# A change to a kernel

A Trainium2 kernel in raw Bass. Each change is traced through the code before it is run; then its result is given, and at the end why.

## The inputs

From the reference program:

~~~python
kernel_name = 'mk_prb_d2_jaxref_r8_3f05f6'
~~~

The reference program's inputs, by name, type and shape:

~~~text
L0_attn_x: float32 [2, 512, 256]
L0_attn_Wq: float32 [128, 256]
L0_attn_Wk: float32 [128, 256]
L0_attn_Wv: float32 [256, 256]
L0_attn_Wo: float32 [256, 256]
L0_ffn_gate_w: float32 [64, 256]
L0_ffn_w1: float32 [64, 176, 256]
L0_ffn_w2: float32 [64, 256, 176]
L0_ffn_w3: float32 [64, 176, 256]
L0_ffn_sw1: float32 [352, 256]
L0_ffn_sw2: float32 [256, 352]
L0_ffn_sw3: float32 [352, 256]
L1_attn_time_maa_k: float32 [1, 1, 256]
L1_attn_time_maa_v: float32 [1, 1, 256]
L1_attn_time_maa_r: float32 [1, 1, 256]
L1_attn_time_maa_g: float32 [1, 1, 256]
L1_attn_time_decay: float32 [32, 1]
L1_attn_time_faaaa: float32 [32, 1]
L1_attn_Wr: float32 [256, 256]
L1_attn_Wk: float32 [256, 256]
L1_attn_Wv: float32 [256, 256]
L1_attn_Wg: float32 [256, 256]
L1_attn_Wo: float32 [256, 256]
L1_attn_gamma: float32 [256]
L1_attn_beta: float32 [256]
L1_ffn_w_fc: float32 [640, 256]
L1_ffn_w_proj: float32 [256, 640]
~~~

## The kernel

This version passes the check below. Parts that the changes do not touch are left out, as marked.

~~~python
import numpy as np
import concourse.bass as bass
from concourse import mybir
from contextlib import ExitStack
F32 = mybir.dt.float32
BF16 = mybir.dt.bfloat16
I32 = mybir.dt.int32
U32 = mybir.dt.uint32
ALU = mybir.AluOpType
ACT = mybir.ActivationFunctionType
AX = mybir.AxisListType.X
P = 128
B, S, D = 2, 512, 256
N = B * S
NT = N // P
TPB = NT // B
DC = D // P
LN_EPS = 1e-5
H0, TOPK, DV = 128, 32, 2
Q4 = P // TOPK
HG = H0 // Q4
PARTS = 3
ROWS = PARTS * PARTS * 2 * Q4
COLS = 1 + 2 * DV
E, INTER, KSEL, CAP = 64, 176, 6, 128
SHARED = 2 * INTER
IC = INTER // 2
SROWS = [128, 128, SHARED - 256]
TAB = D + E
PAD = N + CAP
H1, HN = 32, 8
HH = P // HN
KROWS = PARTS * PARTS * HN
GN_EPS = 1e-5 * 144
FF = 640
FC = FF // P
CONST = {}
for _name, _n in (("ident", P), ("pdist", P), ("steps", P), ("heads", P), ("tokinv", NT), ("vrow", 4), ("slot", 1),
                  ("jdec", 1)):
    CONST[_name] = (sum(n for _, n in CONST.values()), _n)
NCONST = sum(n for _, n in CONST.values())
def constants():
    p = np.arange(P)[:, None]
# ... lines 44 to 55 left out
def block_kernel(nc, x, consts, w_qk, w_v, w_gate, w_sh13, w_sh2, w_o0, w_13, w_2, maa, td_row, td_col, u_row,
# ... lines 57 to 59 left out
    tok_tab = nc.dram_tensor("tok_tab", (PAD, TAB), F32, kind="Internal").ap()
    val_tab = nc.dram_tensor("val_tab", (N * H0, DV), F32, kind="Internal").ap()
    q_dram = nc.dram_tensor("q_dram", (PARTS, 2 * Q4, B, HG, S), BF16, kind="Internal").ap()
    k_dram = nc.dram_tensor("k_dram", (PARTS, 2, B, H0, TOPK), BF16, kind="Internal").ap()
    routed = [nc.dram_tensor(f"routed{i}", (PAD, D), F32, kind="Internal").ap() for i in range(2)]
    kr_dram = nc.dram_tensor("kr_dram", (2, NT, 2, PARTS, HN, HH, P), BF16, kind="Internal").ap()
    ctx = ExitStack()
    with ctx:
        def sb(name, shape, dt=F32):
            return ctx.enter_context(nc.sbuf_tensor(name, shape, dt))
        def sem(name):
            return ctx.enter_context(nc.semaphore(name))
        xs = sb("xs", [P, NT, D])
        xn = sb("xn", [P, NT, TAB])
# ... lines 74 to 83 left out
        gst = sb("gst", [P, 3, TPB * H1])
        nat_tmp = sb("nat_tmp", [P, 2, E])
        def const(name):
            at, n = CONST[name]
            return cst[:, at:at + n]
        ident = const("ident")
        BIGW = 44000
        big = sb("big", [P, BIGW])
        used = [0]
        def carve(words, rows=P, at=None):
            start = used[0] if at is None else at
            if at is None:
                used[0] += words
            assert start + words <= BIGW, (start, words)
            return big[0:rows, start:start + words]
        def v3(ap, a, n):
            return ap.rearrange("p (a n) -> p a n", a=a)
# ... lines 101 to 184 left out
        gnt = carve(TPB * D, at=den_at)
# ... lines 186 to 191 left out
        dif = v3(carve(DC * N, at=vpr_at), DC, N)
        sc_at = used[0]
        carve(16 * N)
        def parts_at(at):
            return carve(PARTS * N, at=at).bitcast(BF16).rearrange("p (a f n) -> p a f n", a=PARTS, f=2)
        kparts, rparts = parts_at(sc_at), parts_at(sc_at + 3 * N)
        hf = v3(carve(FC * N, at=sc_at + 8 * N), FC, N)
        rrest = v3(carve(2 * N, at=sc_at + 13 * N), 2, N)
        def stacked(at):
            return carve(H1 * P // 2, KROWS, at=at).bitcast(BF16).rearrange("p (h n) -> p h n", h=H1)
        ksr = [tuple(stacked(sc_at + at * N) for at in pair) for pair in ((6, 13), (8, 10), (0, 2))]
        rw = v3(carve(2 * N), 2, N)
        kn = v3(carve(NT * D), NT, D)
        vn_at = used[0]
        vn = v3(carve(NT * D), NT, D)
        gn_at = used[0]
        gn = v3(carve(NT * D), NT, D)
        krest = v3(carve(2 * N, at=vn_at), 2, N)
        kwhole = v3(carve(2 * N, at=gn_at), 2, N)
        wmask = carve(H1 * P).rearrange("p (h n) -> p h n", h=H1)
        assert used[0] <= moe_at, (used[0], moe_at)
        PS = [ctx.enter_context(nc.psum_tensor(f"ps{i}", [P, 512], F32)) for i in range(8)]
# ... lines 214 to 297 left out
        s_wm1 = sem("decay_tables_exp")
        s_wmc = sem("decay_mask_causal")
# ... lines 300 to 303 left out
        s_kTp = sem("k1T_in_psum")
        s_k0 = sem("k1_first_parts")
        s_k1 = sem("k1_second_parts")
        s_kf = sem("k1T_whole_copied")
        s_kparts = sem("k1_parts_ready")
        s_r0 = sem("r1_first_parts")
        s_r1 = sem("r1_second_parts")
        s_rparts = sem("r1_parts_ready")
        s_krst = sem("kr1_parts_stored")
        s_krl = [sem(f"kr1_stacked{i}") for i in range(3)]
        s_knp = sem("k1_nat_in_psum")
        s_kn = sem("k1_nat_scaled")
        s_ffd = sem("ff_down_in_psum")
        s_x2 = sem("x2_ready")
        s_rTp = sem("r1T_in_psum")
        s_rw = sem("r1_decayed")
        s_v1p = sem("v1_in_psum")
        s_v1 = sem("v1_copied")
        s_gp = sem("g1_in_psum")
# ... lines 323 to 327 left out
        s_yTp = sem("yT_in_psum")
        s_yT = sem("yT_copied")
        s_kvp = sem("kv_in_psum")
        s_st = sem("state_ready")
        s_ynp = sem("y_nat_in_psum")
        s_yn = sem("y_nat_copied")
        s_gv = sem("group_var_ready")
        s_gs = sem("group_std_ready")
        s_gbh = sem("gamma_beta_halved")
        s_gm = sem("group_scaled")
        s_zs = sem("z_steps")
        s_z = sem("z_ready")
        s_zTp = sem("zT_in_psum")
        s_zT = sem("zT_copied")
        s_op = sem("out_in_psum")
        s_o = sem("out_ready")
        s_out = sem("out_stored")
        s_dve = sem("vector_chain")
        NPAIR = 3 * B
        NG = B * 8
        LAST = NG - 1
        x1_at = [(), (), (0,), (1, 2, 3)]
        oT_at = [(), (0, 1, 2), (3, 4, 5), (6, 7)]
        SLOTS = 4
        KR_DMAS = PARTS + PARTS * PARTS
        UNITS = B * TPB * 2
        block = ctx.enter_context(nc.Block())
        @block.sync
        def _(sp):
# ... lines 357 to 379 left out
            def weights(u, group):
                sp.dma_start(w13r[u].rearrange("p c n -> p (c n)").unsqueeze(1), w13_v[u, :, group, :])\
                  .then_inc(s_wm[u], 16)
                sp.dma_start(w2r[u].rearrange("p c n -> p (c n)").unsqueeze(1), w2_v[u, :, group, :])\
                  .then_inc(s_wm[u], 16)
            w13_v = w_13.rearrange("(g u) p c n -> u p g (c n)", u=SLOTS)
            w2_v = w_2.rearrange("(g u) p c n -> u p g (c n)", u=SLOTS)
            sp.wait_ge(s_gate, 1)
            sp.dma_start(tok_tab[0:N, :].rearrange("(t p) d -> p t d", p=P), xn[:, :, :]).then_inc(s_tab, 16)
            sp.wait_ge(s_dk, 1)
            for b in range(B):
# ... lines 391 to 408 left out
            def q_rows(group):
                for a in range(PARTS):
                    for ap in range(PARTS):
                        first = (a * PARTS + ap) * 2 * Q4
                        sp.dma_start(qx[first:first + 2 * Q4, :, :].rearrange("r c n -> r (c n)").unsqueeze(1),
                                     q_v[a, :, group, :]).then_inc(s_qxl, 16)
            sp.wait_ge(s_qst, 16 * 2 * PARTS * Q4)
            q_rows(slice(0, 1))
            sp.wait_ge(s_qmp, 2)
# ... lines 418 to 421 left out
            def next_weights(g, u, group):
                sp.wait_ge(s_yp, g * SLOTS + (u - SLOTS + 1))
                weights(u, group)
# ... lines 425 to 443 left out
            sp.dma_start(gb[:, 1, :], beta.partition_broadcast(P)).then_inc(s_gb, 16)
            for which, parts, ready in ((0, kparts, s_kparts), (1, rparts, s_rparts)):
                sp.wait_ge(ready, 1)
                for f in range(2):
                    for a in range(PARTS):
                        sp.dma_start(kr_dram[which, :, f, a, :, :, :].rearrange("t c h n -> (c h) t n"),
                                     parts[:, a, f, :].rearrange("p (t n) -> p t n", t=NT)).then_inc(s_krst, 16)
            sp.wait_ge(s_krst, 16 * 4 * PARTS)
            for t in range(NT):
                if t == 0:
                    sp.wait_ge(s_kn, 1)
                if t >= 3:
                    sp.wait_ge(s_a1p, 8 * (t - 2))
                k_rows, r_rows = ksr[t % 3]
                kv, rv = (kr_dram[which, t].rearrange("f a c h n -> a c f (h n)") for which in range(2))
                for a in range(PARTS):
                    rows = slice(a * PARTS * HN, (a + 1) * PARTS * HN)
                    sp.dma_start(k_rows[rows].rearrange("r (f h) n -> r f (h n)", f=2),
                                 kv.rearrange("a c f n -> (a c) f n")).then_inc(s_krl[t % 3], 16)
                    for ap in range(PARTS):
                        row = (a * PARTS + ap) * HN
# ... lines 465 to 471 left out
        def _(pool):
            nc.gpsimd.memset(zero, 0.0).then_inc(s_fill, 1)
            nc.gpsimd.memset(sk_all, 0.0).then_inc(s_fill, 1)
            nc.gpsimd.memset(vps, 0.0).then_inc(s_fill, 1)
            nc.gpsimd.memset(ones[:, :], 1.0)
            nc.gpsimd.memset(rsm[:, 2, :], -0.5).then_inc(s_fill, 1)
            pool.wait_ge(s_fill, 4)
            for h4 in range(Q4):
                last = nc.gpsimd.memset(vps[32 * h4:32 * h4 + 32, :, COLS * h4:COLS * h4 + 1], 1.0)
            last.then_inc(s_fill, 1)
            pool.wait_ge(s_fill, 5)
            for i in range(2):
                nc.gpsimd.dma_start(routed[i].rearrange("(r p) d -> p r d", p=P),
                                    zero[:, 0:D].rearrange("p (a d) -> p a d", a=1).broadcast_to([P, PAD // P, D]))\
                  .then_inc(s_sc[i], 16)
            def rsqrt(n, half):
                t = slice(half * TPB, (half + 1) * TPB)
                pool.wait_ge(s_var, B * n + half + 1)
                nc.gpsimd.tensor_tensor(rstd[:, 1, t], rstd[:, 0, t], rsm[:, 2, t], ALU.pow).then_inc(s_rstd, 1)
            for half in range(B):
                rsqrt(0, half)
            def value_gather(n):
                group, rest = divmod(n, 8)
                if n == NV // B:
                    pool.wait_ge(s_vidx, 2)
                side, c = divmod(rest, 4)
                b, g4 = divmod(group, 8)
                col = (2 * b + side) * HG + 4 * g4 + c
                nc.gpsimd.indirect_dma_start(vals[:, group, side, c, :], None, val_tab,
                                             bass.IndirectOffsetOnAxis(ap=vidxT[:, col:col + 1], axis=0))\
                  .then_inc(s_vg if n >= 8 else s_vg0, 16)
            def token_gather(e):
                if e >= SLOTS:
                    pool.wait_ge(s_y, e - SLOTS + 2)
                nc.gpsimd.indirect_dma_start(xe[:, e % SLOTS, :], None, tok_tab,
                                             bass.IndirectOffsetOnAxis(ap=sidx[:, e:e + 1], axis=0))\
                  .then_inc(s_xe[e % SLOTS], 16)
            def routed_add(e):
                pool.wait_ge(s_y, e + 2)
                pool.wait_ge(s_sc[e % 2], 16 * (1 + e // 2))
                nc.gpsimd.indirect_dma_start(routed[e % 2], bass.IndirectOffsetOnAxis(ap=sidx[:, e:e + 1], axis=0),
                                             ye[:, e % 2, :], None, compute_op=ALU.add)\
                  .then_inc(s_sc[e % 2], 16)
            NV = B * 2 * HG
            FIRST, SECOND = 47, 64
            pool.wait_ge(s_vidx, 1)
            pool.wait_ge(s_vtab, 16)
            done = 0
            while done < FIRST:
                value_gather(done)
                done += 1
            pool.wait_ge(s_sidx, 1)
            pool.wait_ge(s_tab, 32)
            for e in range(SLOTS):
                token_gather(e)
# ... lines 527 to 534 left out
                    if done < NV:
                        value_gather(done)
                        done += 1
            assert done == NV
            for half in range(B):
                rsqrt(1, half)
            pool.wait_ge(s_wm1, 1)
            nc.gpsimd.affine_select(out=wmask, in_=wmask, compare_op=ALU.is_ge, fill=0.0, base=-1,
                                    pattern=[[0, H1], [1, P]], channel_multiplier=-1).then_inc(s_wmc, 1)
            pool.wait_ge(s_mix, 4)
            pool.wait_ge(s_v1, NT)
            nc.gpsimd.memset(vpr, 0.0).then_inc(s_vd, 1)
            pool.wait_ge(s_vd, 1)
            def gated(t):
                z = xn[:, t, 0:D]
                if t == 0:
                    pool.wait_ge(s_gbh, 1)
                    pool.wait_ge(s_g, NT)
                pool.wait_ge(s_gm, t + 1)
                nc.gpsimd.tensor_tensor(z, z, gb[:, 0, :], ALU.mult).then_inc(s_zs, 1)
                pool.wait_ge(s_zs, 2 * t + 1)
                nc.gpsimd.tensor_tensor(z, z, gb[:, 1, :], ALU.add).then_inc(s_zs, 1)
                pool.wait_ge(s_zs, 2 * t + 2)
                nc.gpsimd.tensor_tensor(z, z, gn[:, t, :], ALU.mult).then_inc(s_z, 1)
            for t in range(NT):
                if t >= 2:
                    pool.wait_ge(s_yTp, 2 * (t - 1))
                dst = vpr[:, t % 2, :, :].rearrange("p g (a c) -> p g a c", a=4)[:, :, :, 0:HN]
                nc.gpsimd.tensor_copy(dst, vn[:, t, :].rearrange("p (g a c) -> p g a c", g=8, a=4)).then_inc(s_vd, 1)
                if t >= 4:
                    gated(t - 4)
            for t in range(NT - 4, NT):
                gated(t)
        @block.scalar
        def _(act):
            def xnT_copies(base, tiles=range(NT)):
                for t in tiles:
                    act.wait_ge(s_xnTp, base + t + 1)
                    nc.scalar.activation(xnT[:, :, t * P:(t + 1) * P],
                                         PS[t % 2][:, 0:D].rearrange("p (c n) -> p c n", c=DC), ACT.Copy)\
                      .then_inc(s_xnT, 1)
            for b in range(B):
# ... lines 577 to 605 left out
            def shared_tanh(i):
                rows = SROWS[i // B]
                act.wait_ge(s_shp, i + 1)
                if i == 3:
                    act.wait_ge(s_vtab, 16)
                if i < 3:
                    nc.scalar.activation(sh1[0:rows, i, :], PS[2 * i][0:rows, :], ACT.Copy)
                    nc.scalar.activation(hs[0:rows, i // B, (i % B) * S:(i % B + 1) * S], PS[2 * i + 1][0:rows, :],
                                         ACT.Copy)
                nc.scalar.activation((sga, sgb)[i // 3][0:rows, i % 3, :], PS[2 * (i % 3)][0:rows, :], ACT.Tanh,
                                     scale=0.5).then_inc(s_sht, 1)
# ... lines 617 to 622 left out
            def tokens_in(e, u):
                act.wait_ge(s_xeTp, e + 1)
                nc.scalar.activation(xeT[:, u % 2, :, :], PS[0][:, 0:D].rearrange("p (c n) -> p c n", c=DC),
                                     ACT.Copy).then_inc(s_xeT, 1)
            def tanh(e, u):
                act.wait_ge(s_hp, e + 1)
                nc.scalar.activation(th[:, u % 2, :], PS[1][:, 0:INTER], ACT.Tanh, scale=0.5).then_inc(s_th, 1)
            def scale_out(e, u, free, gate):
                act.wait_ge(s_yp, e + 1)
                act.wait_ge(s_sc[u % 2], free)
                nc.scalar.activation(ye[:, u % 2, :], PS[3][:, 0:D], ACT.Copy, scale=gate).then_inc(s_y, 1)
            def exps(g, u):
                for c in (2 * u, 2 * u + 1):
                    act.wait_ge(s_lp, g * 4 + (c + 1))
                    nc.scalar.activation(ex[:, c, :], PS[4 + c % 2][:, :], ACT.Exp).then_inc(s_ex, 1)
# ... lines 638 to 664 left out
            def oT_copy(t):
                act.wait_ge(s_oTp, t + 1)
                nc.scalar.activation(oT[:, :, t * P:(t + 1) * P],
                                     PS[6 + t % 2][:, 0:D].rearrange("p (c n) -> p c n", c=DC),
                                     ACT.Copy).then_inc(s_oT, 1)
# ... lines 670 to 717 left out
            for t in range(NT):
                act.wait_ge(s_gp, t + 1)
                if t == 0:
                    act.wait_ge(s_knp, NT)
                nc.scalar.activation(gn[:, t, :], PS[t % 4][:, 0:D], ACT.Tanh, scale=0.5).then_inc(s_gt, 1)
            def group_std(t):
                act.wait_ge(s_gv, t + 1)
                g = [gst[:, k, (t % 4) * H1:(t % 4 + 1) * H1] for k in range(2)]
                nc.scalar.activation(g[1], g[0], ACT.Sqrt).then_inc(s_gs, 1)
            for t in range(NT):
                for f in range(2):
                    u = 2 * t + f
                    act.wait_ge(s_yTp, u + 1)
                    if t >= 1 and f == 0:
                        act.wait_ge(s_ynp, t)
                    nc.scalar.activation(yTs[:, f, 0:P], PS[4 + u % 2][:, 0:P], ACT.Copy).then_inc(s_yT, 1)
                    if t >= 2 and f == 0:
                        group_std(t - 2)
                act.wait_ge(s_ynp, t + 1)
                nc.scalar.activation(xn[:, t, 0:D], PS[7][:, 0:D], ACT.Copy).then_inc(s_yn, 1)
            group_std(NT - 2)
            for t in range(NT):
                if t == 4:
                    group_std(NT - 1)
                act.wait_ge(s_zTp, t + 1)
                nc.scalar.activation(xnT[:, :, t * P:(t + 1) * P], PS[t % 2][:, 0:D].rearrange("p (c n) -> p c n", c=DC),
                                     ACT.Copy).then_inc(s_zT, 1)
        @block.vector
        def _(dve):
            steps = [0]
            def note(ins):
                steps[0] += 1
                ins.then_inc(s_dve, 1)
            def settle():
                dve.wait_ge(s_dve, steps[0])
            def link(ins):
                note(ins)
                settle()
            def wide(ap, *shape):
                return ap.broadcast_to([P, *shape])
            def tiles_of(half):
                return range(half * TPB, (half + 1) * TPB)
            def ln_stats(half):
                for t in tiles_of(half):
                    note(nc.vector.bn_stats(stats[:, t, :], xs[:, t, :]))
                settle()
                ln_aggregate(half)
            def ln_aggregate(half):
                for t in tiles_of(half):
                    note(nc.vector.bn_aggr(mv[:, t, :], stats[:, t, :]))
                settle()
                tiles = slice(half * TPB, (half + 1) * TPB)
                nc.vector.tensor_scalar(rstd[:, 0, tiles], mv[:, tiles, 1], LN_EPS, None, ALU.add).then_inc(s_var, 1)
            def ln_apply(n, half):
                dve.wait_ge(s_rstd, B * n + half + 1)
                for t in tiles_of(half):
                    nc.vector.tensor_scalar(xn[:, t, 0:D], xs[:, t, :], mv[:, t, 0:1], rstd[:, 1, t:t + 1],
                                            ALU.subtract, ALU.mult).then_inc(s_xn, 1)
            for half in range(B):
                dve.wait_ge(s_x[half], 16)
# ... lines 778 to 782 left out
            def router_shift():
                dve.wait_ge(s_lgp, 1)
                note(nc.vector.memset(sc[:, :, E:E + 2], -1.0))
                link(nc.vector.tensor_reduce(rsm[:, 0, :], lp, AX, ALU.max))
                nc.vector.tensor_tensor(lg, lp, rsm[:, 0, :].unsqueeze(2).broadcast_to([P, NT, E]), ALU.subtract)\
                  .then_inc(s_lgs, 1)
            def q_rest():
                dve.wait_ge(s_qp0, 1)
                for side in range(2):
                    nc.vector.tensor_tensor(qrest[:, side, :], q32[:, side, :], qparts[:, side, 0, :], ALU.subtract)\
                      .then_inc(s_qr, 1)
# ... lines 794 to 840 left out
            ins.then_inc(s_skey, 1)
            nc.vector.tensor_tensor(xn[:, :, D:TAB], lg, sc[:, :, 0:E], ALU.mult).then_inc(s_gate, 1)
            top = topv.rearrange("p b s n -> p (b s) n")
            link(nc.vector.tensor_tensor(dkf.rearrange("p (x n) -> p x n", n=TOPK), top,
                                         top[:, :, 0:1].broadcast_to([P, B * 2, TOPK]), ALU.subtract))
            def split(src, parts):
                link(nc.vector.tensor_copy(parts[0], src))
                link(nc.vector.tensor_tensor(src, src, parts[0], ALU.subtract))
                link(nc.vector.tensor_copy(parts[1], src))
                return nc.vector.tensor_tensor(parts[2], src, parts[1], ALU.subtract)
            split(dkf, [dkparts[:, a, :] for a in range(PARTS)]).then_inc(s_dk, 1)
            dve.wait_ge(s_skT, 1)
            for r in range(CAP // 8):
                c = slice(8 * r, 8 * r + 8)
                link(nc.vector.max(slots[:, c], slotk))
                if r < CAP // 8 - 1:
                    link(nc.vector.match_replace(slotk, slots[:, c], slotk, 0.0))
            nc.vector.tensor_scalar(slots[:, 0:1], slots[:, 0:1], 0.0, None, ALU.add).then_inc(s_slots, 1)
            dve.wait_ge(s_slotsTp, 1)
            key = nat_tmp[:, 0, :]
# ... lines 861 to 863 left out
            link(nc.vector.tensor_scalar(nat_tmp[:, 1, :], key, 0.0, const("slot"), ALU.is_equal, ALU.mult))
            link(nc.vector.tensor_scalar(key, key, -1.0, float(N), ALU.mult, ALU.add))
            nc.vector.tensor_tensor(sidx, key, nat_tmp[:, 1, :], ALU.add).then_inc(s_sidx, 1)
            def shared_hidden(i):
                rows, k = SROWS[i // B], 2 * (i % 3)
# ... lines 869 to 884 left out
            link(nc.vector.tensor_scalar(tsum[:, 6:8], tsum[:, 4:6], -1.0, None, ALU.mult))
            nc.vector.tensor_scalar(tsum[:, 2:4], tsum[:, 2:4], -1.0, None, ALU.mult).then_inc(s_tsum, 1)
            dve.wait_ge(s_tsum, 1)
            for i in range(3):
                shared_hidden(i)
            def hidden(e, u):
                dve.wait_ge(s_th, e + 1)
                nc.vector.scalar_tensor_tensor(ge[:, u % 2, :], th[:, u % 2, :], 1.0, PS[1][:, 0:INTER],
                                               ALU.add, ALU.mult).then_inc(s_ge, 1)
                dve.wait_ge(s_ge, e + 1)
                nc.vector.scalar_tensor_tensor(hm[:, u % 2, :], ge[:, u % 2, :], 0.5,
                                               PS[1][:, INTER:2 * INTER], ALU.mult, ALU.mult).then_inc(s_hm, 1)
            def hidden_T(e, u):
                dve.wait_ge(s_hTp, e + 1)
                nc.vector.tensor_copy(heT[:, u % 2, :, :], PS[2][0:IC, 0:2 * P].rearrange("p (c n) -> p c n", c=2))\
                  .then_inc(s_hT, 1)
            def out_copy(g):
                dve.wait_ge(s_av, g + 1)
                nc.vector.tensor_copy(avT, PS[6][:, :]).then_inc(s_avT, 1)
            NORM = 9
            def normalise(b, g, k, chosen):
# ... lines 906 to 909 left out
                def part(i):
                    return nat[:, :, :, i:i + 3 * COLS + 1:COLS]
                def of_group(ap):
                    return ap.rearrange("p t (a g c) -> p t g c a", a=Q4, c=4)[:, tiles, k, :, :]\
                             .rearrange("p t g c a -> p t (g c) a")
# ... lines 915 to 917 left out
                V = nc.vector
# ... lines 919 to 934 left out
            def ternary(b, g, col):
                w = ff_w[b][:, col, :].rearrange("p k n -> p (k n)")
                for step, make in enumerate((
                        lambda: nc.vector.tensor_scalar(tern_t, w, tsum[:, 4 + b:5 + b], None, ALU.is_gt),
                        lambda: nc.vector.scalar_tensor_tensor(tern_t, w, tsum[:, 6 + b:7 + b], tern_t,
                                                               ALU.is_lt, ALU.subtract),
                        lambda: nc.vector.scalar_tensor_tensor(tern_t, tern_t, tsum[:, 2 + b:3 + b], w,
                                                               ALU.mult, ALU.subtract),
                        lambda: nc.vector.tensor_tensor(w, tern_t, w, ALU.add))):
                    make().then_inc(s_tern, 1)
                    dve.wait_ge(s_tern, g * 4 + (step + 1))
            def x1_add(t):
                dve.wait_ge(s_x1p, t + 1)
                nc.vector.tensor_tensor(xs[:, t, :], PS[4 + t % 2][:, 0:D], xs[:, t, :], ALU.add).then_inc(s_x1, 1)
            def group(g, b, k, after=None):
                for u in range(SLOTS):
                    if g is LAST and u == 3:
# ... lines 952 to 973 left out
            def routed_adds(half):
                tiles = slice(half * TPB, (half + 1) * TPB)
                for i in range(2):
                    link(nc.vector.tensor_tensor(xs[:, tiles, :], xs[:, tiles, :], racc[i][:, tiles, :], ALU.add))
# ... lines 978 to 996 left out
            def square(i):
                dve.wait_ge(s_relu, i + 1)
                h = hf[:, i % FC, (i // FC) * S:(i // FC + 1) * S]
                nc.vector.tensor_tensor(h, h, h, ALU.mult).then_inc(s_sq, 1)
# ... lines 1001 to 1009 left out
            def mixture(k):
                for c in range(DC):
                    ins = nc.vector.scalar_tensor_tensor(mix[:, k % 2, c * N:(c + 1) * N], dif[:, c, :],
                                                         maat[:, 2 * k + c:2 * k + c + 1], xnT[:, c, :],
                                                         ALU.mult, ALU.add)
                    if c < DC - 1:
                        note(ins)
                ins.then_inc(s_mix, 1)
# ... lines 1018 to 1029 left out
            for i in range(4):
# ... lines 1031 to 1034 left out
                nc.vector.tensor_tensor(rw[:, f, cols].rearrange("p (t n) -> p t n", n=P),
                                        PS[4 + i][:, :].rearrange("p (t n) -> p t n", n=P),
                                        wb[:, f, :].unsqueeze(1).broadcast_to([P, TPB, P]), ALU.mult).then_inc(s_rw, 1)
            dve.wait_ge(s_k1, 1)
            nc.vector.tensor_tensor(kparts[:, 2], krest, kparts[:, 1], ALU.subtract).then_inc(s_kparts, 1)
            def x2_add(t):
                dve.wait_ge(s_ffd, t + 1)
                nc.vector.tensor_tensor(xs[:, t, :], PS[t % 4][:, 0:D], xs[:, t, :], ALU.add).then_inc(s_x2, 1)
            dve.wait_ge(s_gb, 32)
            nc.vector.tensor_scalar(gb[:, :, :], gb[:, :, :], 0.5, None, ALU.mult).then_inc(s_gbh, 1)
            for t in range(4):
                x2_add(t)
            dve.wait_ge(s_r1, 1)
            nc.vector.tensor_tensor(rparts[:, 2], rrest, rparts[:, 1], ALU.subtract).then_inc(s_rparts, 1)
            for t in range(4, NT):
                x2_add(t)
            mixture(3)
            for t in range(NT):
# ... lines 1053 to 1055 left out
                nc.vector.tensor_tensor(kn[:, t, :].rearrange("p (f c h) -> p f c h", f=2, c=HN),
                                        PS[4 + t % 4][:, 0:D].rearrange("p (f c h) -> p f c h", f=2, c=HN),
                                        kdec.rearrange("p (f h) -> p f h", f=2).unsqueeze(2)
                                        .broadcast_to([P, 2, HN, HH]), ALU.mult).then_inc(s_kn, 1)
            dve.wait_ge(s_wmc, 1)
            for h in range(H1):
                note(nc.vector.scalar_tensor_tensor(wmask[:, h, :], ident, urow[:, h:h + 1], wmask[:, h, :],
# ... lines 1063 to 1068 left out
            def state_update(u):
                f = u % 2
                dve.wait_ge(s_kvp, (u // 8) * 6 + u % 8 + 1)
                link(nc.vector.tensor_tensor(kvt, PS[6][:, 0:P], const("heads"), ALU.mult))
                nc.vector.scalar_tensor_tensor(state[:, f, :], state[:, f, :], wall[:, f:f + 1], kvt,
                                               ALU.mult, ALU.add).then_inc(s_st, 1)
            def norm_parts(t):
                y = xn[:, t, 0:D].rearrange("p (h n) -> p h n", n=HN)
                g = [gst[:, k, (t % 4) * H1:(t % 4 + 1) * H1] for k in range(3)]
                sq = gnt[:, (t % 4) * D:(t % 4 + 1) * D].rearrange("p (h n) -> p h n", n=HN)
                return y, g, sq
            def per_head(g):
                return g.unsqueeze(2).broadcast_to([P, H1, HN])
            def group_means(t):
                y, g, _ = norm_parts(t)
                dve.wait_ge(s_yn, t + 1)
                link(nc.vector.tensor_reduce(g[0], y, AX, ALU.add))
                link(nc.vector.tensor_scalar(g[1], g[0], 1.0 / HN, None, ALU.mult))
                link(nc.vector.tensor_tensor(y, y, per_head(g[1]), ALU.subtract))
            def group_variances(t):
                y, g, sq = norm_parts(t)
                link(nc.vector.tensor_tensor(sq, y, y, ALU.mult))
                link(nc.vector.tensor_reduce(g[0], sq, AX, ALU.add))
                nc.vector.tensor_scalar(g[0], g[0], 1.0 / HN, GN_EPS, ALU.mult, ALU.add).then_inc(s_gv, 1)
            def group_scale(t):
                y, g, _ = norm_parts(t)
                dve.wait_ge(s_gs, t + 1)
                link(nc.vector.reciprocal(g[1], g[1]))
                link(nc.vector.tensor_tensor(g[2], g[1], g[1], ALU.mult))
                link(nc.vector.tensor_tensor(g[2], g[2], g[0], ALU.mult))
                link(nc.vector.tensor_scalar(g[2], g[2], -0.5, 1.5, ALU.mult, ALU.add))
                link(nc.vector.tensor_tensor(g[1], g[1], g[2], ALU.mult))
                nc.vector.tensor_tensor(y, y, per_head(g[1]), ALU.mult).then_inc(s_gm, 1)
            norm_stages = (group_means, group_variances, group_scale)
            for u in range(UNITS):
                if u % 8 == 0:
                    if u:
                        dve.wait_ge(s_yTp, u)
                    nc.vector.memset(state, 0.0).then_inc(s_st, 1)
                    dve.wait_ge(s_st, 7 * (u // 8) + 1)
                f = u % 2
                for q in range(4):
                    a = 4 * u + q
                    dve.wait_ge(s_a1p, a + 1)
                    if a >= 8:
                        dve.wait_ge(s_yTp, u - 1)
                    heads = slice(HH * f + 4 * q, HH * f + 4 * q + 4)
                    nc.vector.tensor_tensor(aring[:, a % 8, :].rearrange("p (h n) -> p h n", h=4),
                                            PS[q][:, :].rearrange("p (h n) -> p h n", h=4), wmask[:, heads, :],
                                            ALU.mult).then_inc(s_a1, 1)
                if u >= 1 and (u - 1) % 8 < 6:
                    state_update(u - 1)
                for stage, norm in enumerate(norm_stages):
                    t, odd = divmod(u - 3 - stage, 2)
                    if t >= 0 and not odd:
                        norm(t)
            group_means(NT - 1)
            group_variances(NT - 2)
            group_variances(NT - 1)
            group_scale(NT - 2)
            group_scale(NT - 1)
            for t in range(NT):
                dve.wait_ge(s_op, t + 1)
                nc.vector.tensor_tensor(xs[:, t, :], PS[4 + t % 4][:, 0:D], xs[:, t, :], ALU.add).then_inc(s_o, 1)
        @block.tensor
        def _(pe):
            def product(o, pairs):
                for n, (w, m) in enumerate(pairs):
                    last = nc.tensor.matmul(o, w, m, start=(n == 0), stop=(n == len(pairs) - 1))
                return last
            def transposes(src, bank, done):
                for c in range(DC):
                    last = nc.tensor.transpose(bank[:, c * P:(c + 1) * P], src[:, c * P:(c + 1) * P], ident)
                last.then_inc(done, 1)
            def xn_transposes(base, tiles=range(NT)):
                for t in tiles:
                    pe.wait_ge(s_xn, base + t + 1)
                    if base + t >= 2:
                        pe.wait_ge(s_xnT, base + t - 1)
                    transposes(xn[:, t, 0:D], PS[t % 2], s_xnTp)
            def tok(t):
                return slice(t * P, (t + 1) * P)
            def half(b):
                return slice(b * S, (b + 1) * S)
            def qk_product(k, b, done):
                product(PS[(4, 2)[k] + b][:, :],
                        [(wqk[:, c, k * H0:(k + 1) * H0], xnT[:, c, half(b)]) for c in range(DC)]).then_inc(done, 1)
# ... lines 1156 to 1183 left out
            def shared_up(i):
                rows, c0 = SROWS[i // B], P * (i // B)
                if i >= 3:
                    pe.wait_ge(s_sht, i - 2)
                for k in range(2):
                    last = product(PS[2 * (i % 3) + k][0:rows, :],
                                   [(wsh13[:, c, k * SHARED + c0:k * SHARED + c0 + rows], xnT[:, c, half(i % B)])
                                    for c in range(DC)])
                last.then_inc(s_shp, 1)
# ... lines 1193 to 1205 left out
            def tokens_T(u, gathered):
                pe.wait_ge(s_xe[u % SLOTS], gathered)
                transposes(xe[:, u % SLOTS, 0:D], PS[0], s_xeTp)
            def up(e, u, loaded):
                pe.wait_ge(s_wm[u % SLOTS], loaded)
                pe.wait_ge(s_xeT, e + 1)
                product(PS[1][:, 0:2 * INTER],
                        [(xeT[:, u % 2, c, :], w13r[u % SLOTS][:, c, :]) for c in range(DC)]).then_inc(s_hp, 1)
            def hidden_T(e, u):
                pe.wait_ge(s_hm, e + 1)
                for c in range(2):
                    last = nc.tensor.transpose(PS[2][0:IC, c * P:(c + 1) * P],
                                               hm[:, u % 2, c * IC:(c + 1) * IC], ident)
                last.then_inc(s_hTp, 1)
            def down(e, u):
                pe.wait_ge(s_hT, e + 1)
                product(PS[3][:, 0:D], [(heT[:, u % 2, c, :], w2r[u % SLOTS][:, c, :]) for c in range(2)])\
                    .then_inc(s_yp, 1)
            sk_v = sk.rearrange("p (g c) n -> p c g n", c=4)
            def logits(g, c, group):
                if c == 0:
                    pe.wait_ge(s_qxl, g * (16 * PARTS * PARTS) + 16 * PARTS * PARTS)
                if c >= 2:
                    pe.wait_ge(s_ex, g * 4 + (c - 1))
                nc.tensor.matmul(PS[4 + c % 2][:, :], sk_v[:, c, group, :].rearrange("p g n -> p (g n)"), qx[:, c, :],
                                 start=True, stop=True).then_inc(s_lp, 1)
            def weighted(g):
                pe.wait_ge(s_vpr, g + 1)
                pe.wait_ge(s_ex, g * 4 + 4)
                for c in range(4):
                    last = nc.tensor.matmul(PS[6][32 * c:32 * c + 32, :], vps[:, c, :], ex[:, c, :],
                                            start=True, stop=True, skip_group_check=True)
                last.then_inc(s_av, 1)
            def to_natural(g):
                pe.wait_ge(s_avT, g + 1)
                for t in range(TPB):
                    last = nc.tensor.transpose(PS[7][:, tok(t)], avT[:, tok(t)], ident)
                last.then_inc(s_natp, 1)
            def oT_transposes(t):
                if t == 0:
                    pe.wait_ge(s_nrm, 9 * NG)
                if t >= 2:
                    pe.wait_ge(s_oT, t - 1)
                transposes(onat[:, t, :], PS[6 + t % 2], s_oTp)
            def x1_product(t):
                pe.wait_ge(s_oT, t + 1)
                if t >= 2:
                    pe.wait_ge(s_x1, t - 1)
                product(PS[4 + t % 2][:, 0:D],
                        [(oT[:, c, tok(t)], wo0[:, c, :]) for c in range(DC)] +
                        [(hs[0:SROWS[c], c, tok(t)], wsh2[0:SROWS[c], c, :]) for c in range(3)]).then_inc(s_x1p, 1)
# ... lines 1257 to 1282 left out
            pe.wait_ge(s_hs, 3)
            pe.wait_ge(s_skl, 16 * (2 * Q4 * B + PARTS - 1))
            for c in range(4):
                logits(0, c, slice(0, 1))
# ... lines 1287 to 1310 left out
            def mixed(k, c, cols):
                return mix[:, k % 2, c * N + cols.start:c * N + cols.stop]
            def project_T(k, w, bank, done):
                for i in range(4):
                    f, n = divmod(i, 2)
                    product(PS[bank + i][:, :], [(w5[:, w, c, f * P:(f + 1) * P], mixed(k, c, half(n))) for c in range(DC)])\
                        .then_inc(done, 1)
            def project(k, w, bank, bank_free, done):
                for t in range(NT):
                    bank_free(t)
                    product(PS[bank + t % 4][:, 0:D], [(mixed(k, c, tok(t)), w5[:, w, c, :]) for c in range(DC)])\
                        .then_inc(done, 1)
# ... lines 1323 to 1334 left out
            for t in range(NT):
                pe.wait_ge(s_rw, min(t + 1, 4))
                if t >= 4:
                    pe.wait_ge(s_kn, t - 3)
                for f in range(2):
                    last = nc.tensor.transpose(PS[4 + t % 4][:, f * P:(f + 1) * P], kwhole[:, f, tok(t)], ident)
                last.then_inc(s_knp, 1)
            def v_bank(t):
                pe.wait_ge(s_kn, min(t + 5, NT))
                if t >= 4:
                    pe.wait_ge(s_v1, t - 3)
            pe.wait_ge(s_mix, 3)
            project(2, 2, 4, v_bank, s_v1p)
            def g_bank(t):
                if t < 4:
                    pe.wait_ge(s_x2, t + 5)
                else:
                    pe.wait_ge(s_g, t - 3)
# ... lines 1353 to 1385 left out
            def state_product(u):
                t, f = divmod(u, 2)
                b, g = divmod(t, TPB)
                if g < TPB - 1:
                    n = 6 * b + 2 * g + f
                    if n:
                        pe.wait_ge(s_st, n + b + (1 if n % 6 else 0))
                    nc.tensor.matmul(PS[6][:, 0:P], kn[:, t, f * P:(f + 1) * P], vn[:, t, f * P:(f + 1) * P],
                                     start=True, stop=True).then_inc(s_kvp, 1)
            def y_natural(t):
                pe.wait_ge(s_yT, 2 * t + 2)
                if t >= 1:
                    pe.wait_ge(s_yn, t)
                for f in range(2):
                    last = nc.tensor.transpose(PS[7][:, f * P:(f + 1) * P], yTs[:, f, 0:P], ident)
                last.then_inc(s_ynp, 1)
# ... lines 1402 to 1412 left out
            def z_transposes(t):
                pe.wait_ge(s_z, t + 1)
                if t == 0:
                    pe.wait_ge(s_a1, 4 * UNITS)
                if t >= 2:
                    pe.wait_ge(s_zT, t - 1)
                transposes(xn[:, t, 0:D], PS[t % 2], s_zTp)
# ... lines 1420 to 1431 left out
def kernel(**inputs):
# ... lines 1433 to 1435 left out
    def chunks(w):
        c = w.shape[0] // P
        return np.ascontiguousarray(w.reshape(c, P, w.shape[1]).transpose(1, 0, 2))
# ... lines 1439 to 1443 left out
    def by_channel(w):
        return w.reshape(2, HH, HN, D).transpose(0, 2, 1, 3).reshape(D, D)
    arrays = {
# ... lines 1447 to 1458 left out
        "td_col": np.tile(td.reshape(2, 1, HH), (1, HN, 1)).reshape(2, P).T,
# ... lines 1460 to 1469 left out
    args = [nc.dram_tensor(k, v.shape, mybir.dt.from_np(v.dtype), kind="ExternalInput").ap() for k, v in arrays.items()]
    out = nc.dram_tensor("out", (B, S, D), F32, kind="ExternalOutput").ap()
# ... lines 1472 to 1475 left out
~~~

## The check

Each version is built for the chip and then run in the instruction-level simulator with its race detector on. The run must end, and the outputs must be finite and agree with the reference within bounds. A version can fail by a data race, a semaphore race, a deadlock, NaN or inf, wrong values, a read of memory that it has not written, or a refusal by the build. The simulator fills memory that was never written with NaN and refuses most reads of bytes that still belong to an earlier tile.

## Change 1, to the kernel above

~~~diff
--- before.py
+++ after.py
@@ -31,6 +31,7 @@
 H1, HN = 32, 8
 HH = P // HN
 KROWS = PARTS * PARTS * HN
+ZROW = KROWS // 32 * 32
 GN_EPS = 1e-5 * 144
 FF = 640
 FC = FF // P
@@ -198,8 +199,9 @@
         hf = v3(carve(FC * N, at=sc_at + 8 * N), FC, N)
         rrest = v3(carve(2 * N, at=sc_at + 13 * N), 2, N)
         def stacked(at):
-            return carve(H1 * P // 2, KROWS, at=at).bitcast(BF16).rearrange("p (h n) -> p h n", h=H1)
-        ksr = [tuple(stacked(sc_at + at * N) for at in pair) for pair in ((6, 13), (8, 10), (0, 2))]
+            return carve(H1 * P // 2, at=at).bitcast(BF16).rearrange("p (h n) -> p h n", h=H1)
+        ksr_at = ((6, 13), (8, 10), (0, 2))
+        ksr = [tuple(stacked(sc_at + at * N) for at in pair) for pair in ksr_at]
         rw = v3(carve(2 * N), 2, N)
         kn = v3(carve(NT * D), NT, D)
         vn_at = used[0]
@@ -310,6 +312,7 @@
         s_r1 = sem("r1_second_parts")
         s_rparts = sem("r1_parts_ready")
         s_krst = sem("kr1_parts_stored")
+        s_krz = sem("kr1_rows_zeroed")
         s_krl = [sem(f"kr1_stacked{i}") for i in range(3)]
         s_knp = sem("k1_nat_in_psum")
         s_kn = sem("k1_nat_scaled")
@@ -334,7 +337,10 @@
         s_gv = sem("group_var_ready")
         s_gs = sem("group_std_ready")
         s_gbh = sem("gamma_beta_halved")
-        s_gm = sem("group_scaled")
+        s_gmean = sem("group_means_ready")
+        s_gc = sem("group_means_subtracted")
+        s_gq = sem("group_squares_ready")
+        s_gr = sem("group_scale_ready")
         s_zs = sem("z_steps")
         s_z = sem("z_ready")
         s_zTp = sem("zT_in_psum")
@@ -450,9 +456,9 @@
                                      parts[:, a, f, :].rearrange("p (t n) -> p t n", t=NT)).then_inc(s_krst, 16)
             sp.wait_ge(s_krst, 16 * 4 * PARTS)
             for t in range(NT):
-                if t == 0:
-                    sp.wait_ge(s_kn, 1)
-                if t >= 3:
+                if t < 3:
+                    sp.wait_ge(s_krz, t + 1)
+                else:
                     sp.wait_ge(s_a1p, 8 * (t - 2))
                 k_rows, r_rows = ksr[t % 3]
                 kv, rv = (kr_dram[which, t].rearrange("f a c h n -> a c f (h n)") for which in range(2))
@@ -541,30 +547,52 @@
             pool.wait_ge(s_wm1, 1)
             nc.gpsimd.affine_select(out=wmask, in_=wmask, compare_op=ALU.is_ge, fill=0.0, base=-1,
                                     pattern=[[0, H1], [1, P]], channel_multiplier=-1).then_inc(s_wmc, 1)
+            pool.wait_ge(s_wmc, 1)
+            for slot, (free, count) in enumerate(((s_rparts, 1), (s_kn, 1), (s_krst, 16 * 4 * PARTS))):
+                pool.wait_ge(free, count)
+                for at in ksr_at[slot]:
+                    last = nc.gpsimd.memset(big[ZROW:P, sc_at + at * N:sc_at + at * N + H1 * P // 2], 0.0)
+                last.then_inc(s_krz, 1)
             pool.wait_ge(s_mix, 4)
             pool.wait_ge(s_v1, NT)
+            pool.wait_ge(s_krz, 3)
             nc.gpsimd.memset(vpr, 0.0).then_inc(s_vd, 1)
             pool.wait_ge(s_vd, 1)
+            def heads_and(t, k):
+                g = gst[:, k, (t % 4) * H1:(t % 4 + 1) * H1]
+                return xn[:, t, 0:D].rearrange("p (h n) -> p h n", n=HN), g.unsqueeze(2).broadcast_to([P, H1, HN])
+            def centred(t):
+                y, g = heads_and(t, 1)
+                pool.wait_ge(s_gmean, t + 1)
+                nc.gpsimd.tensor_tensor(y, y, g, ALU.subtract).then_inc(s_gc, 1)
             def gated(t):
                 z = xn[:, t, 0:D]
+                y, g = heads_and(t, 1)
                 if t == 0:
                     pool.wait_ge(s_gbh, 1)
                     pool.wait_ge(s_g, NT)
-                pool.wait_ge(s_gm, t + 1)
+                pool.wait_ge(s_gr, t + 1)
+                nc.gpsimd.tensor_tensor(y, y, g, ALU.mult).then_inc(s_zs, 1)
+                pool.wait_ge(s_zs, 3 * t + 1)
                 nc.gpsimd.tensor_tensor(z, z, gb[:, 0, :], ALU.mult).then_inc(s_zs, 1)
-                pool.wait_ge(s_zs, 2 * t + 1)
+                pool.wait_ge(s_zs, 3 * t + 2)
                 nc.gpsimd.tensor_tensor(z, z, gb[:, 1, :], ALU.add).then_inc(s_zs, 1)
-                pool.wait_ge(s_zs, 2 * t + 2)
+                pool.wait_ge(s_zs, 3 * t + 3)
                 nc.gpsimd.tensor_tensor(z, z, gn[:, t, :], ALU.mult).then_inc(s_z, 1)
             for t in range(NT):
                 if t >= 2:
                     pool.wait_ge(s_yTp, 2 * (t - 1))
                 dst = vpr[:, t % 2, :, :].rearrange("p g (a c) -> p g a c", a=4)[:, :, :, 0:HN]
                 nc.gpsimd.tensor_copy(dst, vn[:, t, :].rearrange("p (g a c) -> p g a c", g=8, a=4)).then_inc(s_vd, 1)
-                if t >= 4:
-                    gated(t - 4)
-            for t in range(NT - 4, NT):
-                gated(t)
+                if t >= 2:
+                    centred(t - 2)
+                if t >= 3:
+                    gated(t - 3)
+            centred(NT - 2)
+            gated(NT - 3)
+            centred(NT - 1)
+            gated(NT - 2)
+            gated(NT - 1)
         @block.scalar
         def _(act):
             def xnT_copies(base, tiles=range(NT)):
@@ -724,6 +752,9 @@
                 act.wait_ge(s_gv, t + 1)
                 g = [gst[:, k, (t % 4) * H1:(t % 4 + 1) * H1] for k in range(2)]
                 nc.scalar.activation(g[1], g[0], ACT.Sqrt).then_inc(s_gs, 1)
+            def group_squares(t):
+                act.wait_ge(s_gc, t + 1)
+                nc.scalar.activation(gnt[:, (t % 4) * D:(t % 4 + 1) * D], xn[:, t, 0:D], ACT.Square).then_inc(s_gq, 1)
             for t in range(NT):
                 for f in range(2):
                     u = 2 * t + f
@@ -733,9 +764,12 @@
                     nc.scalar.activation(yTs[:, f, 0:P], PS[4 + u % 2][:, 0:P], ACT.Copy).then_inc(s_yT, 1)
                     if t >= 2 and f == 0:
                         group_std(t - 2)
+                    if t >= 1 and f == 0:
+                        group_squares(t - 1)
                 act.wait_ge(s_ynp, t + 1)
                 nc.scalar.activation(xn[:, t, 0:D], PS[7][:, 0:D], ACT.Copy).then_inc(s_yn, 1)
             group_std(NT - 2)
+            group_squares(NT - 1)
             for t in range(NT):
                 if t == 4:
                     group_std(NT - 1)
@@ -1077,28 +1111,37 @@
                 g = [gst[:, k, (t % 4) * H1:(t % 4 + 1) * H1] for k in range(3)]
                 sq = gnt[:, (t % 4) * D:(t % 4 + 1) * D].rearrange("p (h n) -> p h n", n=HN)
                 return y, g, sq
-            def per_head(g):
-                return g.unsqueeze(2).broadcast_to([P, H1, HN])
-            def group_means(t):
+            def group_means(t, step):
                 y, g, _ = norm_parts(t)
-                dve.wait_ge(s_yn, t + 1)
-                link(nc.vector.tensor_reduce(g[0], y, AX, ALU.add))
-                link(nc.vector.tensor_scalar(g[1], g[0], 1.0 / HN, None, ALU.mult))
-                link(nc.vector.tensor_tensor(y, y, per_head(g[1]), ALU.subtract))
-            def group_variances(t):
-                y, g, sq = norm_parts(t)
-                link(nc.vector.tensor_tensor(sq, y, y, ALU.mult))
-                link(nc.vector.tensor_reduce(g[0], sq, AX, ALU.add))
-                nc.vector.tensor_scalar(g[0], g[0], 1.0 / HN, GN_EPS, ALU.mult, ALU.add).then_inc(s_gv, 1)
-            def group_scale(t):
-                y, g, _ = norm_parts(t)
-                dve.wait_ge(s_gs, t + 1)
-                link(nc.vector.reciprocal(g[1], g[1]))
-                link(nc.vector.tensor_tensor(g[2], g[1], g[1], ALU.mult))
-                link(nc.vector.tensor_tensor(g[2], g[2], g[0], ALU.mult))
-                link(nc.vector.tensor_scalar(g[2], g[2], -0.5, 1.5, ALU.mult, ALU.add))
-                link(nc.vector.tensor_tensor(g[1], g[1], g[2], ALU.mult))
-                nc.vector.tensor_tensor(y, y, per_head(g[1]), ALU.mult).then_inc(s_gm, 1)
+                if step == 0:
+                    dve.wait_ge(s_yn, t + 1)
+                    note(nc.vector.tensor_reduce(g[0], y, AX, ALU.add))
+                if step == 1:
+                    settle()
+                    nc.vector.tensor_scalar(g[1], g[0], 1.0 / HN, None, ALU.mult).then_inc(s_gmean, 1)
+            def group_variances(t, step):
+                _, g, sq = norm_parts(t)
+                if step == 0:
+                    dve.wait_ge(s_gq, t + 1)
+                    note(nc.vector.tensor_reduce(g[0], sq, AX, ALU.add))
+                if step == 1:
+                    settle()
+                    nc.vector.tensor_scalar(g[0], g[0], 1.0 / HN, GN_EPS, ALU.mult, ALU.add).then_inc(s_gv, 1)
+            def group_scale(t, step):
+                _, g, _ = norm_parts(t)
+                if step == 0:
+                    dve.wait_ge(s_gs, t + 1)
+                    note(nc.vector.reciprocal(g[1], g[1]))
+                if step == 1:
+                    settle()
+                    link(nc.vector.tensor_tensor(g[2], g[1], g[1], ALU.mult))
+                    note(nc.vector.tensor_tensor(g[2], g[2], g[0], ALU.mult))
+                if step == 2:
+                    settle()
+                    note(nc.vector.tensor_scalar(g[2], g[2], -0.5, 1.5, ALU.mult, ALU.add))
+                if step == 3:
+                    settle()
+                    nc.vector.tensor_tensor(g[1], g[1], g[2], ALU.mult).then_inc(s_gr, 1)
             norm_stages = (group_means, group_variances, group_scale)
             for u in range(UNITS):
                 if u % 8 == 0:
@@ -1116,17 +1159,16 @@
                     nc.vector.tensor_tensor(aring[:, a % 8, :].rearrange("p (h n) -> p h n", h=4),
                                             PS[q][:, :].rearrange("p (h n) -> p h n", h=4), wmask[:, heads, :],
                                             ALU.mult).then_inc(s_a1, 1)
+                    for stage, norm in enumerate(norm_stages):
+                        t, odd = divmod(u - 3 - stage, 2)
+                        if t >= 0 and not odd:
+                            norm(t, q)
                 if u >= 1 and (u - 1) % 8 < 6:
                     state_update(u - 1)
-                for stage, norm in enumerate(norm_stages):
-                    t, odd = divmod(u - 3 - stage, 2)
-                    if t >= 0 and not odd:
-                        norm(t)
-            group_means(NT - 1)
-            group_variances(NT - 2)
-            group_variances(NT - 1)
-            group_scale(NT - 2)
-            group_scale(NT - 1)
+            for norm, t in ((group_means, NT - 1), (group_variances, NT - 2), (group_variances, NT - 1),
+                            (group_scale, NT - 2), (group_scale, NT - 1)):
+                for step in range(4):
+                    norm(t, step)
             for t in range(NT):
                 dve.wait_ge(s_op, t + 1)
                 nc.vector.tensor_tensor(xs[:, t, :], PS[4 + t % 4][:, 0:D], xs[:, t, :], ALU.add).then_inc(s_o, 1)
~~~

### Trace

1. The diff, hunk by hunk.
 - `ZROW = KROWS // 32 * 32`: KROWS = 3·3·8 = 72, so ZROW = 64.
 - `stacked` loses its row limit, giving 128 rows; `ksr_at` names the offsets.
 - Semaphores: `s_krz` added; `s_gm` replaced by `s_gmean`, `s_gc`, `s_gq`, `s_gr`.
 - sync: for t < 3 the wait is `s_krz >= t+1`, replacing `s_kn >= 1`.
 - gpsimd: zeroing of rows 64–127 of six stacked buffers; `centred` and a per-head multiply in `gated`; new loop order.
 - scalar: `group_squares` writes `gnt` from `xn`.
 - vector: three norm stages cut into steps and spread over the q loop; in-place `xn` work removed.

2. Which bytes do the memsets hit? With N = 1024, `H1 * P // 2` = 2048 words = 2N. In units of N past `sc_at`: kparts 0–3, rparts 3–6, hf 8–13, rrest 13–15. Slot 0 covers 6–8 and 13–15; slot 1 covers 8–12; slot 2 covers 0–4. All lie inside `carve(16 * N)`. Partition start 64 with 64 rows of fp32 zeros in SBUF is a plain GpSimd memset, and zero bits are also bf16 zero.

3. Are those bytes free?
 - Slot 0 waits for `s_rparts`, set by `nc.vector.tensor_tensor(rparts[:, 2], rrest, rparts[:, 1], ...)`, the printed last reader of rrest. Bytes 6–8 have no other named user in this printed layout.
 - Slot 1 waits for `s_kn >= 1`. The vector queue runs all eight `x2_add` calls first, and `x2_add(7)` waits `s_ffd >= 8`, so the down products have finished reading hf.
 - Slot 2 waits for `16 * 4 * PARTS` = 192 on `s_krst`. There are 2·2·3 = 12 stores of 16, so 192 means that every store from both parts buffers has landed.

4. Does `s_krz` cover both memsets of a slot, given that only `last` carries it? The Trainium skill's PSUM page calls GpSimdE's queue strict FIFO. Its GPSIMD page says that a core starts N+1 after finishing its share of N and that completion needs all eight cores. Completion of the second memset therefore includes the first.

5. Do the loads meet the memsets on rows 64–71? SP waits `s_krz >= 1, 2, 3` for t = 0, 1, 2 before its loads into slots 0, 1, 2. Rows 72–127 are never loaded and stay zero when t = 3..7 reuse the slots after `s_a1p >= 8*(t-2)`. PE's reads of the stacked buffers are left out; if they take all 128 rows, each is initialised, ordered through `s_krz` and the loads on `s_krl`.

6. Can the new Pool waits close a cycle? Pool issues `s_wmc` first, so the vector engine's later `dve.wait_ge(s_wmc, 1)` is not held. SP issues its 12 stores before any `s_krz` wait. `s_kn`, `s_rparts` and `s_kparts` precede the vector engine's wait for `s_wmc`. The printed lines close no cycle; the vpr memset merely starts later.

7. Norm stages by number. Means run at u = 2t+3, variances at 2t+4, scale at 2t+5. With UNITS = 16, the loop covers means 0–6, variances 0–5 and scale 0–5; the tail covers means 7, variances 6 and 7, scale 6 and 7. Every tile occurs once in order, so each new semaphore reaches 8. Within a stage, `settle()` precedes each use of a noted result: g0 before the mean, the reciprocal before the product, g2 before each rewrite.

8. The order on one tile: `s_yn` → reduce, mean, `s_gmean` → Pool subtract, `s_gc` → Square into gnt, `s_gq` → reduce to g0, `s_gv` → Sqrt overwrites g1, `s_gs` → refined reciprocal in g1, `s_gr` → Pool multiply. Sqrt cannot overwrite g1 under the subtract, because `s_gv` descends from `s_gc`. `gated` counts three `s_zs` per tile: waits 3t+1, 3t+2, 3t+3 match the scale multiply, gamma multiply and beta add, so each in-place read follows a completed write.

9. Is a four-slot buffer reused early? Means(t+4) writes g1 at u = 2t+11 while `gated(t)` read it on Pool. Variances(t+2) at u = 2t+8 waits for `s_gq >= t+3`, from the square after `centred(t+2)`. Pool issues that after `gated(t)`, whose multiply has already passed `pool.wait_ge(s_zs, 3 * t + 1)`. For gnt, Square(t+4) follows gmean(t+4), after the vector engine settled reduce(t). Both are closed.

10. Do the waits moved into q = 0 deadlock the vector engine? At odd u = 2t+1, means(t-1) needs `s_yn >= t` and scale(t-2) needs `s_gs >= t-1`. The latter comes from scalar after it copies yT(2t), that is yT(u-1). Only the first a1 of unit u has then been issued, so PE must reach y(u-1) before it needs the second. The PE loop, lines 1402–1412, is left out. At u = 8, however, the vector code waits `s_yTp >= 8` before any a1 of unit 8; hence y(7) cannot lie behind A1 of unit 9, which needs that a1 to free PS[0]. In a uniform loop the same holds for every u.

11. `s_yn >= t` needs `y_natural(t-1)`, whose exact position is unseen. Its inputs are yT up to unit 2t-1, and scalar takes it before copying yT(2t). Only a position after A1(2t+2) would fail; no printed line places it there. This remains the residual doubt.

12. Does scalar block harmfully in `group_squares(t-1)` after yT(2t)? It needs gmean at u = 2t+1, q = 1. The required `s_yn >= t` was produced earlier on the same queue, and `group_std(t-2)` precedes the square, so scale can pass too. Pool's predecessors, copy(t+1) with `s_yTp >= 2t` and `gated(t-3)`, concern earlier units. No cycle.

13. The tail. Pool runs centred 6, gated 5, centred 7, gated 6, gated 7. Scalar runs std 6, squares 7, zT 0–3, std 7. Variances 7 needs squares 7, which needs gmean 8, issued first in the vector tail. zT 0–3 needs z 0–3, and gated 3 ran in the Pool loop. z 4 and z 5 need no std 7. It drains.

14. Operands: all Pool tensors are in SBUF; the per-head broadcast is [128, 32, 8] on both sides; Square writes 256 contiguous fp32 values. The semaphore count grows by four; the total cannot be formed, and the skill gives 256.

15. Weighing: no printed fault on data, order or values. The riskiest new access is the slot 1 memset over hf, closed by `(s_kn, 1)` following `dve.wait_ge(s_ffd, t + 1)` at t = 7; the residual risk is a deadlock from the unseen place of `y_natural`. The forecast is a pass.

Verdict before the run: it passes the check (chance of passing: 82 in 100).

### Result

The version passed the check.

## Why change 1 passed

A near version failed with a data race:

~~~text
RaceCondition: Serialization hazard (Pool instruction with Q7 core 4 writing SBUF partitions 64-79 then Pool instruction with Q7 core 0 writing SBUF partitions 64-79): the earlier instruction is Pool instruction #277 and engine Pool is only synchronized with Pool instructions through #276 when the current instruction issues; two Q7 cores both reading, or both writing, the same 16 SBUF partitions at the same time can corrupt data and hang the Pool engine (seen on trn2 hardware). Make the Pool engine wait for the earlier instruction's completion before it issues the current one.
Earlier instruction:
[cut]
~~~

From that version to this one (the hunks that bear on the fault; 6 others are left out):

~~~diff
--- before.py
+++ after.py
@@ -545,4 +548,5 @@
             nc.gpsimd.affine_select(out=wmask, in_=wmask, compare_op=ALU.is_ge, fill=0.0, base=-1,
                                     pattern=[[0, H1], [1, P]], channel_multiplier=-1).then_inc(s_wmc, 1)
+            pool.wait_ge(s_wmc, 1)
             for slot, (free, count) in enumerate(((s_rparts, 1), (s_kn, 1), (s_krst, 16 * 4 * PARTS))):
                 pool.wait_ge(free, count)
@@ -552,16 +556,27 @@
             pool.wait_ge(s_mix, 4)
             pool.wait_ge(s_v1, NT)
+            pool.wait_ge(s_krz, 3)
             nc.gpsimd.memset(vpr, 0.0).then_inc(s_vd, 1)
             pool.wait_ge(s_vd, 1)
+            def heads_and(t, k):
+                g = gst[:, k, (t % 4) * H1:(t % 4 + 1) * H1]
+                return xn[:, t, 0:D].rearrange("p (h n) -> p h n", n=HN), g.unsqueeze(2).broadcast_to([P, H1, HN])
+            def centred(t):
+                y, g = heads_and(t, 1)
+                pool.wait_ge(s_gmean, t + 1)
+                nc.gpsimd.tensor_tensor(y, y, g, ALU.subtract).then_inc(s_gc, 1)
             def gated(t):
                 z = xn[:, t, 0:D]
+                y, g = heads_and(t, 1)
                 if t == 0:
                     pool.wait_ge(s_gbh, 1)
                     pool.wait_ge(s_g, NT)
-                pool.wait_ge(s_gm, t + 1)
+                pool.wait_ge(s_gr, t + 1)
+                nc.gpsimd.tensor_tensor(y, y, g, ALU.mult).then_inc(s_zs, 1)
+                pool.wait_ge(s_zs, 3 * t + 1)
                 nc.gpsimd.tensor_tensor(z, z, gb[:, 0, :], ALU.mult).then_inc(s_zs, 1)
-                pool.wait_ge(s_zs, 2 * t + 1)
+                pool.wait_ge(s_zs, 3 * t + 2)
                 nc.gpsimd.tensor_tensor(z, z, gb[:, 1, :], ALU.add).then_inc(s_zs, 1)
-                pool.wait_ge(s_zs, 2 * t + 2)
+                pool.wait_ge(s_zs, 3 * t + 3)
                 nc.gpsimd.tensor_tensor(z, z, gn[:, t, :], ALU.mult).then_inc(s_z, 1)
             for t in range(NT):
~~~

The riskiest spot is on Pool itself. `affine_select` on `wmask` starts at partition 0, so core 4 writes partitions 64-79. The next Pool compute instruction is the memset of `big[ZROW:P, ...]`. ZROW = 72 // 32 * 32 = 64, and cores count from the operand's start, so core 0 writes those same partitions.

The rule comes from the message: two Q7 cores must not both write the same 16 partitions at once, even at different bytes, so Pool must wait for the earlier completion. The skill's GPSIMD page adds that consecutive Pool instructions are no barrier between cores.

`pool.wait_ge(s_wmc, 1)`, the increment carried by the `affine_select`, supplies that wait. The near version had only the slot wait `(s_rparts, 1)`, a Vector result that says nothing about the `affine_select`. Its message, "core 4 writing" then "core 0 writing", matches this pair; #277 is likely the `affine_select`, as the message does not name it.

The mirror pair, the last zeroing memset (core 0 on 64-79) then `memset(vpr, 0.0)` (core 4, if `vpr` spans all partitions; its carve is not printed), is closed by `pool.wait_ge(s_krz, 3)`. Dropping that alone: not run.

On a chip. No chip run of this version is shown, and a pass in the simulator leaves that open.

The trace in hindsight. The forecast was right, but the core hazard was never tested. Step 6 read `s_wmc` only for cycles, step 4 compared only two memsets with the same start, and step 15 ranked the `hf` memset riskiest. The data-order checks in steps 3, 8 and 9 hold on recount.

Step 7 says "each new semaphore reaches 8"; `s_krz` is also new and reaches 3. The four norm semaphores do reach 8.

Steps 5, 10 and 11 rested partly on left-out lines: PE's reads of the stacked buffers and the place of `y_natural`. The pass settles, for the simulator, the doubt about a deadlock in step 11.

To carry over. When a change adds a Pool compute instruction that starts at a partition other than 0, work out which Q7 core serves each 16 partitions there and in its Pool neighbours, and look for a wait that covers the earlier one's completion, or an explicit drain, even if the bytes are disjoint.
